# A change to a kernel

A Trainium2 kernel in raw Bass. Each change is traced through the code before it is run; then its result is given, and at the end why.

## The inputs

From the reference program:

~~~python
kernel_name = 'mk_gnn_resnorm_d2_gnn_r64_e0b596'
~~~

The reference program's inputs, by name, type and shape:

~~~text
x: float32 [100000, 32]
src: int32 [25000]
dst: int32 [25000]
edge_attr_16: float32 [25000, 16]
L0_gnn_drone_feat: float32 [64, 16]
L0_gnn_node_W: float32 [64, 32]
L0_gnn_node_b: float32 [64]
L0_gnn_drone_W: float32 [64, 16]
L0_gnn_drone_b: float32 [64]
L0_gnn_convW0: float32 [256, 64]
L0_gnn_att_src0: float32 [4, 64]
L0_gnn_att_dst0: float32 [4, 64]
L0_gnn_convb0: float32 [64]
L0_gnn_ln_g0: float32 [64]
L0_gnn_ln_b0: float32 [64]
L0_gnn_convW1: float32 [256, 64]
L0_gnn_att_src1: float32 [4, 64]
L0_gnn_att_dst1: float32 [4, 64]
L0_gnn_convb1: float32 [64]
L0_gnn_ln_g1: float32 [64]
L0_gnn_ln_b1: float32 [64]
L0_gnn_out_W: float32 [32, 64]
L0_gnn_out_b: float32 [32]
L1_gnn_W_bond: float32 [16, 1024]
L1_gnn_b_bond: float32 [1024]
L1_gnn_W_ih: float32 [96, 32]
L1_gnn_W_hh: float32 [96, 32]
L1_gnn_b_ih: float32 [96]
L1_gnn_b_hh: float32 [96]
~~~

## The kernel

This version passes the check below. Parts that the changes do not touch are left out, as marked.

~~~python
import numpy as np
import concourse.bass as bass
from concourse import mybir
from contextlib import ExitStack
F32 = mybir.dt.float32
I32 = mybir.dt.int32
ALU = mybir.AluOpType
ACT = mybir.ActivationFunctionType
AX = mybir.AxisListType
P = 128
N_NODES, N_EDGES = 100000, 25000
XF, HF, HEADS, BONDF, STEPS = 32, 64, 4, 16, 4
T = -(-N_EDGES // P)
# ... lines 14 to 17 left out
BT = 28
EB = T // BT
QB = BT // 4
PAY = 2 + BONDF
SORT_T, HEAD = 256, 64
MID, LIFT, IDX_BITS = N_NODES // 2, 256, 15
FAR = float(np.finfo(np.float32).max)
EPS = 1e-5
BIG = 1e30
PARTS = [(0, 512), (512, 384)]
# ... lines 28 to 33 stand in the diff
K_JUNK = K_EDGE + T
K_END = K_JUNK + T
W_H0A, W_H0B = 0, P
W_XW = [2 * P, 2 * P + 512]
W_IH = W_XW[1] + 512
W_HH = W_IH + 3 * P
W_COL = W_HH + 3 * P
(C_NODEB, C_DRONEB, C_OUTB, C_BIHR, C_BIHZ, C_BIHN, C_BHHR, C_BHHZ, C_BHHN) = range(9)
C_CONVB, C_G, C_B = [9, 12], [10, 13], [11, 14]
N_COL = 15
W_END = W_COL + N_COL
# ... lines 45 to 49 left out
V_DF = V_DW + P
V_END = V_DF + 1
D_WC = [0, P]
D_OA, D_OB = 2 * P, 3 * P
D_RS, D_RD = [4 * P, 4 * P + 24], [4 * P + 48, 4 * P + 72]
# ... lines 55 to 63 stand in the diff
        def sem(name):
            return ctx.enter_context(nc.semaphore(name))
        def dram(name, shape, dt):
            return nc.dram_tensor(name, shape, dt, kind="Internal").ap()
        lists = dram("lists", (2, HEAD + P * SORT_T), F32)
# ... lines 69 to 74 left out
        ht_dram = [dram(f"ht_dram{l}", (EB, P, QB * 512), F32) for l in range(2)]
        h1d_dram = dram("h1d_dram", (EB, P, QB * 256), F32)
        xs_dram = dram("xs_dram", (P, T * XF), F32)
        xt_dram = dram("xt_dram", (EB, P, QB * 256), F32)
# ... lines 79 to 81 left out
        wt = sb("wt", W_END)
        dv = sb("dv", D_END)
        r1 = sb("r1", T * HF)
        r2 = sb("r2", T * HF)
        r3 = sb("r3", 2 * QB * 512)
        stage = sb("stage", 2 * BT * HF)
        l12 = sb("l12", 12 * T)
# ... lines 89 to 91 left out
        ps = ctx.enter_context(nc.psum_tensor("ps", [P, 8, 512], F32))
        def k(c, n=P):
            return kc[:, c:c + n]
        ident = k(K_ID)
        def col(c):
            return wt[:, W_COL + c:W_COL + c + 1]
        def dcol(c):
            return dv[:, c:c + 1]
# ... lines 100 to 113 left out
        def barrier(eng, who, clear=()):
            ends[who] += 1
            eng.drain().then_inc(phase_ended, 1)
            if who == "sp":
# ... lines 118 to 120 left out
                eng.sem_inc(phase_begins, 1)
            else:
                eng.wait_ge(phase_begins, ends[who])
        def phase_sems(phase, names):
            return [nc.alloc_semaphore(name=f"{phase}_{n}") for n in names.split()]
        def phase_over(sems):
            for s in sems:
                nc.release_semaphore(s)
        def loop(eng, n, body):
            with eng.Fori(0, n // 2) as i:
                body(2 * i, i, 0)
                body(2 * i + 1, i, 1)
            body(n - 1, n // 2, 0)
# ... lines 134 to 142 left out
        x_in, h1_in, agg_in = sem("x_in"), sem("h1_in"), sem("agg_in")
# ... lines 144 to 149 left out
        prep_pe, prep_dve = sem("prep_pe"), sem("prep_dve")
        sentinel_ready = sem("sentinel_ready")
        fl, fl_pe = sem("fl"), sem("fl_pe")
        tl_d, tl_p = sem("tl_d"), sem("tl_p")
        sx, sx_act = sem("sx"), sem("sx_act")
# ... lines 155 to 160 stand in the diff
            sp.dma_start(wt[:], weights).then_inc(ld, 16)
            sp.dma_start(pw, prep).then_inc(ld, 16)
            sp.dma_start(src_t, src.rearrange("(p t) -> p t", t=T)).then_inc(ld_keys, 16)
            sp.dma_start(dst_t, dst.rearrange("(p t) -> p t", t=T)).then_inc(ld_keys, 16)
            sp.dma_start(pay_s[:, :, 2:PAY], attr.rearrange("(p t) c -> p t c", t=T)).then_inc(ld_pay, 16)
# ... lines 166 to 170 left out
        def prep_dve_(dve):
# ... lines 172 to 175 left out
            v.memset(dcol(D_EPS), EPS)
            dve.wait_ge(ld, 48)
            dve.wait_ge(prep_pe, 1)
            v.tensor_tensor(dcol(D_C0), ps[:, 0, 0:1], col(C_NODEB), ALU.add).then_inc(prep_dve, 1)
            dve.wait_ge(prep_dve, 1)
            v.tensor_tensor(dcol(D_C0), dcol(D_C0), col(C_DRONEB), ALU.add)
            for l in range(2):
                v.tensor_single_scalar(dv[:, D_WC[l]:D_WC[l] + P], ps[:, 1 + l, 0:P], 1.0 / HEADS, ALU.mult)
                v.tensor_copy(dv[:, D_RS[l]:D_RS[l] + 24], ps[:, 1 + l, 128:152])
# ... lines 185 to 197 stand in the diff
            mm(ps[:, 0, 0:1], pw[:, V_DW:V_DW + P], pw[:, V_DF:V_DF + 1], start=True, stop=True)
            for l in range(2):
                wh = [pw[:, V_WH[l] + h * P:V_WH[l] + (h + 1) * P] for h in range(HEADS)]
                for h in range(HEADS):
                    mm(ps[:, 1 + l, 0:P], wh[h], k(K_C64), start=h == 0, stop=h == HEADS - 1)
# ... lines 203 to 206 left out
                    mm(ps[:, 1 + l, 152:176], wh[h], pw[:, V_AD1[l] + 24 * h:V_AD1[l] + 24 * h + 24],
                       start=h == 0, stop=False)
                    mm(ps[:, 1 + l, 152:176], wh[h], pw[:, V_AD2[l] + 24 * h:V_AD2[l] + 24 * h + 24],
                       start=False, stop=h == HEADS - 1)
# ... lines 211 to 217 stand in the diff
        W = 2 * SORT_T
        pair = [r3[:, 2 * T + i * W:2 * T + (i + 1) * W] for i in range(2)]
        turn_sign = r3[:, 2 * T + 2 * W:2 * T + 2 * W + 7 * P].rearrange("p (k c) -> p k c", k=7)
        lay_f, lay_i = (r3[:, 3072 + i * 512:3584 + i * 512] for i in range(2))
        lay_i = lay_i.bitcast(I32)
        lay_g, lay_h = (r3[:, 4096 + i * 512:4608 + i * 512].bitcast(I32) for i in range(2))
        odd = r3[:, 5120:5121]
# ... lines 225 to 231 left out
        def sort_start(dve):
# ... lines 233 to 238 left out
            dve.sem_inc(pay_ready, 1)
# ... lines 240 to 244 left out
            chain_dv(dve, v.tensor_single_scalar(keyf, keyf, float(MID), ALU.subtract))
# ... lines 246 to 265 left out
        def sort_dve(dve):
# ... lines 267 to 277 left out
            def turn(sign):
                dve.sem_inc(s_turn, 1)
# ... lines 280 to 300 left out
            dve.sem_inc(lists_sorted, 1)
            dve.sem_inc(s_turn, 1)
# ... lines 303 to 335 left out
        dense_sems = phase_sems("dn", "in0 in1 sh0 sh1 sx0 sx1 tr xt hm h0 z2 s2 v2 l2 r2 f2 a2 h1 z3 s3 t1 t1e v3 l3 r3 f3 a3 "
# ... lines 337 to 340 left out
        phase_over(dense_sems)
        off = [0]
# ... lines 343 to 355 left out
        h2b, sq2, sq3, rs2, rs3 = wides[6:11]
# ... lines 357 to 362 left out
        def blk(ap, b):
            return ap[bass.ds(b, 1)].rearrange("o p f -> (o p) f")
# ... lines 365 to 368 left out
        class At:
# ... lines 370 to 375 left out
            def half(self, d):
# ... lines 377 to 394 left out
        def dense_sp(sp):
            def load(at_, d):
                sp.dma_start(xr[at_.ring(d, 2)], blk(x_blk, at_.block(d))).then_inc(n_in[at_.ring(d, 2)], 16)
            def body(at_):
                if at_.has(3):
                    after(sp, n_tr, at_, 1)
                    load(at_, 3)
                if at_.has(-2):
                    after(sp, n_t1e, at_, -2)
                    sp.dma_start(blk(h1_blk, at_.block(-2)), h1o[at_.ring(-2, 2)]).then_inc(n_sh[at_.ring(-2, 2)], 16)
                if at_.has(-4):
                    after(sp, n_t5e, at_, -4)
                    sp.dma_start(blk(x1_blk, at_.block(-4)), x1o[at_.ring(-4, 2)]).then_inc(n_sx[at_.ring(-4, 2)], 16)
            load(At(0, 0), 0)
            load(At(0, 0), 1)
# ... lines 410 to 413 left out
        def dense_pe(pe):
            mm, tr = nc.tensor.matmul, nc.tensor.transpose
            def body(at_):
                def split(first, weight, data, done):
                    for h in range(2):
                        m = mm(ps[:, first + h, :], weight[h] if isinstance(weight, tuple) else weight,
                               data[:, h * 512:(h + 1) * 512] if data.shape[1] > 512 else data, start=True, stop=True)
                    m.then_inc(done, 1)
                if at_.has(-1):
                    after(pe, n_h0, at_, -1)
                    after(pe, n_f2, at_, -2)
                    split(0, dv[:, D_WC[0]:D_WC[0] + P], hb[at_.ring(-1, 2)], n_z2)
                if at_.has(0):
                    after(pe, n_xt, at_, 0)
                    after(pe, n_t5e, at_, -4)
                    split(6, (wt[:, W_H0A:W_H0A + P], wt[:, W_H0B:W_H0B + P]), xt_b[at_.ring(0, 4)], n_hm)
# ... lines 430 to 436 stand in the diff
                    split(2, dv[:, D_WC[1]:D_WC[1] + P], h1b[at_.ring(-2, 2)], n_z3)
                if at_.has(-3):
                    after(pe, n_h2, at_, -3)
                    after(pe, n_h0, at_, 0)
                    mm(ps[:, 6, :], k(K_C32), xt_b[at_.ring(-3, 4)], start=True, stop=False)
                    mm(ps[:, 6, :], dv[:, D_OA:D_OA + P], h2b[:, 0:512], start=False, stop=False)
                    mm(ps[:, 6, :], dv[:, D_OB:D_OB + P], h2b[:, 512:1024], start=False, stop=True).then_inc(n_x1, 1)
                if at_.has(-2):
                    after(pe, n_l2, at_, -1)
                    for j in range(8):
                        t = tr(ps[:, 4 + j // 4, j % 4 * P:(j % 4 + 1) * P],
                               h1b[at_.ring(-2, 2)][:, j * P:(j + 1) * P], ident)
                    t.then_inc(n_t1, 1)
                if at_.has(-3):
                    after(pe, n_s4, at_, -3)
                    mm(ps[:, 7, :], dv[:, D_J32:D_J32 + P], sq4, start=True, stop=True).then_inc(n_v4, 1)
# ... lines 453 to 459 stand in the diff
                    after(pe, n_l4, at_, -3)
                    for j in range(4):
                        t = tr(ps[:, 7, j * P:(j + 1) * P], xr[at_.ring(1, 2)][:, j * P:(j + 1) * P], ident)
                    t.then_inc(n_tr, 1)
                if at_.has(-3):
                    after(pe, n_f4, at_, -3)
                    for j in range(4):
                        t = tr(ps[:, 6, j * P:(j + 1) * P], rs4[:, j * P:(j + 1) * P], ident)
                    t.then_inc(n_t5, 1)
            dense_rounds(pe, body)
        def dense_act(act):
            a = nc.scalar.activation
            def body(at_):
                def log(out_, in_, ready, at_d, done):
                    after(act, ready, at_, at_d)
                    a(out_, in_, ACT.Ln, bias=dcol(D_EPS)).then_inc(done, 1)
# ... lines 476 to 478 left out
                if at_.has(-1):
                    after(act, n_z2, at_, -1)
                    a(wide(sq2), two(0), ACT.Square, bias=dcol(D_BC[0])).then_inc(n_s2, 1)
                if at_.has(0):
                    after(act, n_hm, at_, 0)
                    after(act, n_h1, at_, -2)
                    a(wide(hb[at_.ring(0, 2)]), two(6), ACT.Identity, bias=dcol(D_C0)).then_inc(n_h0, 1)
                if at_.has(-1):
                    after(act, n_h1, at_, -2)
                    log(wide(rs2), two(4), n_v2, -1, n_l2)
                    power(rs2, n_l2, -1, n_r2)
                if at_.has(-2):
                    after(act, n_z3, at_, -2)
                    a(wide(sq3), two(2), ACT.Square, bias=dcol(D_BC[1])).then_inc(n_s3, 1)
                if at_.has(-3):
                    after(act, n_x1, at_, -3)
                    a(sq4, ps[:, 6, :], ACT.Square, bias=dcol(D_OBC)).then_inc(n_s4, 1)
# ... lines 496 to 501 left out
                if at_.has(1):
                    after(act, n_tr, at_, 1)
                    a(xt_b[at_.ring(1, 4)], ps[:, 7, :], ACT.Identity).then_inc(n_xt, 1)
# ... lines 505 to 508 left out
        def dense_dve(dve):
            v = nc.vector
            def scaled(at_, d, z, bias, rs, rooted, done):
                after(dve, rooted, at_, d)
                v.scalar_tensor_tensor(out=rs, in0=z, scalar=bias, in1=rs, op0=ALU.add, op1=ALU.mult).then_inc(done, 1)
            def shifted(at_, d, l, tn, scaled_, done):
                after(dve, scaled_, at_, d)
                v.tensor_scalar(tn, tn, col(C_G[l]), col(C_B[l]), ALU.mult, ALU.add).then_inc(done, 1)
# ... lines 517 to 519 left out
            def body(at_):
                if at_.has(-4):
                    after(dve, n_t5, at_, -4)
                    if at_.has(-6):
                        dve.wait_ge(n_sx[at_.ring(-4, 2)], 16 * at_.half(-4))
# ... lines 525 to 533 left out
                if at_.has(-2):
                    after(dve, n_t1, at_, -2)
                    if at_.has(-4):
                        dve.wait_ge(n_sh[at_.ring(-2, 2)], 16 * at_.half(-2))
# ... lines 538 to 623 left out
        def carry_pe(pe, kk, reverse=False):
# ... lines 625 to 627 left out
            tr(ps[0:kk, 6, 0:P], end_c[:, 0:kk], ident).then_inc(tl_p, 1)
            ntl["pe_d"] += 1
            pe.wait_ge(tl_d, ntl["pe_d"])
            tr(ps[:, 7, 0:kk], lanes[0:kk, (1 if reverse else 0):(1 if reverse else 0) + P],
               ident[0:kk, 0:kk]).then_inc(tl_p, 1)
            ntl["pe_d"] += 1
        y64 = r1[:].rearrange("p (f t) -> p f t", t=T)
        rows64 = r2[:].rearrange("p (t f) -> p t f", f=HF)
        xg = r1[:].rearrange("p (d t f) -> p d t f", d=2, f=XF)
        SB = BT * XF
        x1rows = r2[:, 0:T * XF].rearrange("p (t f) -> p t f", f=XF)
        stg = [stage[:, s * BT * HF:(s + 1) * BT * HF] for s in range(2)]
        ht = [r3[:, s * QB * 512:(s + 1) * QB * 512].rearrange("p (q h d c) -> p q h d c", q=QB, h=2, d=2)
              for s in range(2)]
        ht_flat = [r3[:, s * QB * 512:(s + 1) * QB * 512] for s in range(2)]
# ... lines 643 to 648 stand in the diff
            s_tr, s_xt, s_hm, s_ht, s_lg, s_l12, s_free, s_st, s_off = sems[4:]
            phase_over(sems)
            ahead_ht = 2 * l
            def sp_(sp):
                def load(b, slot):
                    if l == 0:
                        sp.dma_start(stg[slot].rearrange("p (d c) -> p d c", d=2),
                                     r1[:].rearrange("p (d c) -> p d c", d=2)[:, :, bass.ds(b * SB, SB)])\
                            .then_inc(s_in[slot], 16)
                    else:
                        sp.dma_start(stg[slot], r2[:, bass.ds(b * (BT * HF), BT * HF)])\
                            .then_inc(s_in[slot], 16)
                        sp.dma_start(ht[slot][:, :, :, 1, :],
                                     blk(h1d_dram, b).rearrange("p (q h c) -> p q h c", q=QB, h=2)
                                     ).then_inc(s_inh[slot], 16)
                def body(b, half, slot, ahead=True):
                    if ahead:
                        sp.wait_ge(s_l12, b + 1)
                        sp.sem_inc(s_off, 1)
                        sp.wait_ge((x_in, h1_in)[l], b + 2)
                        load(b + 1, 1 - slot)
                    sp.wait_ge(s_ht, QB * b + QB + ahead_ht)
                    sp.dma_start(blk(ht_dram[l], b), ht_flat[slot]).then_inc(s_st, 16)
                    if l == 0:
                        sp.dma_start(blk(xt_dram, b), xtb[slot]).then_inc(s_st, 16)
                    sp.wait_ge(s_st, (32 - 16 * l) * b + (32 - 16 * l))
                    sp.sem_inc(s_free, 1)
                sp.wait_ge((x_in, h1_in)[l], 1)
                sp.sem_inc(s_free, 2)
                load(0, 0)
                with sp.Fori(0, EB // 2) as i:
                    body(2 * i, i, 0)
                    body(2 * i + 1, i, 1)
                body(EB - 1, EB // 2, 0, ahead=False)
            def pe_(pe):
                mm, tr = nc.tensor.matmul, nc.tensor.transpose
                def body(b, half, slot):
                    pe.wait_ge(s_in[slot], 16 * half + 16)
                    if l == 1:
                        pe.wait_ge(s_inh[slot], 16 * half + 16)
                    def logits(q):
                        pe.wait_ge(s_ht, QB * b + q + 1 + ahead_ht)
# ... lines 691 to 695 left out
                        m.then_inc(s_lg, 1)
                    for q in range(QB):
                        pe.wait_ge((s_xt, s_ht)[l], QB * b + q + 1)
                        if l == 0:
                            tr(ps[:, q % 2, 0:P], stg[slot][:, q * P:(q + 1) * P], ident)
                            tr(ps[:, q % 2, P:2 * P], stg[slot][:, SB + q * P:SB + (q + 1) * P],
                               ident).then_inc(s_tr, 1)
                            pe.wait_ge(s_xt, QB * b + q + 3)
                            rhs = xtb[slot][:, q * 256:(q + 1) * 256]
                            mm(ps[:, 2 + q % 2, 0:256], wt[:, W_H0A:W_H0A + P], rhs, start=True, stop=True)
                            mm(ps[:, 2 + q % 2, 256:512], wt[:, W_H0B:W_H0B + P], rhs,
                               start=True, stop=True).then_inc(s_hm, 1)
                        else:
                            tr(ps[:, q % 2, 0:P], stg[slot][:, (2 * q) * P:(2 * q + 1) * P], ident)
                            tr(ps[:, q % 2, P:2 * P], stg[slot][:, (2 * q + 1) * P:(2 * q + 2) * P],
                               ident).then_inc(s_tr, 1)
# ... lines 712 to 715 left out
            def act_(act):
                a = nc.scalar.activation
                def body(b, half, slot):
                    act.wait_ge(s_free, b + 1)
                    for q in range(QB):
                        act.wait_ge(s_tr, QB * b + q + 1)
                        if l == 0:
                            a(xtb[slot][:, q * 256:(q + 1) * 256], ps[:, q % 2, 0:256],
                              ACT.Identity).then_inc(s_xt, 1)
                            act.wait_ge(s_hm, QB * b + q + 1)
                            a(ht[slot][:, q].rearrange("p h d c -> p (h d c)"), ps[:, 2 + q % 2, :],
                              ACT.Identity, bias=dcol(D_C0)).then_inc(s_ht, 1)
                        else:
                            a(ht[slot][:, q, :, 0, :], ps[:, q % 2, 0:256].rearrange("p (h c) -> p h c", h=2),
                              ACT.Identity).then_inc(s_ht, 1)
                    act.wait_ge(s_lg, QB * b + QB)
                    a(l12v[:, :, bass.ds(b * BT, BT)],
                      ps[:, 4 + slot, 0:12 * BT].rearrange("p (t j) -> p j t", j=12),
                      ACT.Identity).then_inc(s_l12, 1)
                act.sem_inc((s_xt, s_ht)[l], 2)
                act.sem_inc(s_l12, 1)
                loop(act, EB, body)
            return sp_, pe_, act_, sems
        nsx = [0]
        nar = [r2[:, i * HEADS * T:(i + 1) * HEADS * T].rearrange("p (h t) -> p h t", h=HEADS) for i in range(7)]
        def softmax_dve(dve, l):
# ... lines 742 to 782 left out
            dve.sem_inc(sx_act, 1)
# ... lines 784 to 821 left out
        def gat_values(l):
            sems = phase_sems(f"v{l}", "in0 in1 mm pr fd y")
            s_in = sems[0:2]
            s_mm, s_pr, s_fd, s_y = sems[2:]
            phase_over(sems)
            PB = 2 * QB
            def sp_(sp):
                def load(b, slot):
                    sp.dma_start(ht_flat[slot], blk(ht_dram[l], b)).then_inc(s_in[slot], 16)
                def body(b, half, slot):
                    sp.wait_ge(s_y, PB * b + 1)
                    load(b + 1, 1 - slot)
                load(0, 0)
                with sp.Fori(0, EB // 2) as i:
                    body(2 * i, i, 0)
                    body(2 * i + 1, i, 1)
            def pe_(pe):
                mm = nc.tensor.matmul
                def body(b, half, slot):
                    pe.wait_ge(s_in[slot], 16 * half + 16)
                    for j in range(PB):
                        pe.wait_ge(s_pr, PB * b + j + 1)
                        for d in range(2):
                            m = mm(ps[:, 2 * (j % 2) + d, :], ht[slot][:, j // 2, j % 2, d, :],
                                   wt[:, W_XW[l]:W_XW[l] + 512], start=True, stop=True)
                        m.then_inc(s_mm, 1)
                loop(pe, EB, body)
            def dve_(dve):
                v = nc.vector
                def finish(b, j):
                    g = j % 2
                    dve.wait_ge(s_pr, PB * b + j + 3)
                    v.tensor_tensor(fold[g], prod[g][:, 0:512], prod[g][:, 512:1024], ALU.add).then_inc(s_fd, 1)
                    dve.wait_ge(s_fd, PB * b + j + 1)
                    v.tensor_reduce(y64[:, :, bass.ds(b * BT + 2 * j, 2)].rearrange("p f t -> p t f"),
                                    fold[g].rearrange("p (t h f) -> p t f h", t=2, h=HEADS),
                                    AX.X, ALU.add).then_inc(s_y, 1)
                def body(b, half, slot):
                    for j in range(PB):
                        g = j % 2
                        dve.wait_ge(s_mm, PB * b + j + 1)
                        v.tensor_tensor(
                            prod[g].rearrange("p (d u f) -> p d u f", d=2, u=2 * HEADS),
                            ps[:, 2 * g:2 * g + 2, :].rearrange("p d (u f) -> p d u f", u=2 * HEADS),
                            alv[:, :, bass.ds(b * BT + 2 * j, 2), :].rearrange("p d t h -> p d (t h)")
                            .unsqueeze(3).broadcast_to([P, 2, 2 * HEADS, HF]),
                            ALU.mult).then_inc(s_pr, 1)
                        if j:
                            finish(b, j - 1)
                    finish(b, PB - 1)
                dve.sem_inc(s_pr, 2)
                loop(dve, EB, body)
            return sp_, pe_, dve_, sems
        nscn = [0]
        steps = nst[:, 0:16 * T]
        def tile_flags(dve, flag):
            nc.vector.tensor_copy(steps.rearrange("p (i t) -> p i t", t=T),
                                  flag.unsqueeze(1).broadcast_to([P, 16, T])).then_inc(sc, 1)
# ... lines 880 to 893 left out
        def gat_post(l):
            sems = phase_sems(f"p{l}", "in0 in1 sel tmp row tr st z zc sq v sd rs rt re r tn rl hn to oe free dma")
            s_in = sems[0:2]
            (s_sel, s_tmp, s_row, s_tr, s_st, s_z, s_zc, s_sq, s_v, s_sd, s_rs, s_rt, s_re, s_r, s_tn, s_rl,
             s_hn, s_to, s_oe, s_free, s_dma) = sems[2:]
            phase_over(sems)
# ... lines 900 to 906 left out
            def sp_(sp):
                def load(b, slot):
                    if l == 0:
                        sp.dma_start(res[slot].rearrange("p (q h c) -> p q h c", q=QB, h=2),
                                     blk(ht_dram[0], b).rearrange("p (q h d c) -> p q h d c", q=QB, h=2, d=2)
                                     [:, :, :, 1, :]).then_inc(s_in[slot], 16)
                    else:
                        sp.dma_start(res[slot], blk(h1d_dram, b)).then_inc(s_in[slot], 16)
                        sp.dma_start(xin[slot].rearrange("p (q c) -> p q c", q=QB),
                                     blk(xt_dram, b).rearrange("p (q d c) -> p q d c", q=QB, d=2)
                                     [:, :, 1, :]).then_inc(s_in[slot], 16)
                def body(b, half, slot, ahead=True):
                    if ahead:
                        sp.wait_ge(s_oe, NU * b + 2)
                        load(b + 1, 1 - slot)
                    if l == 0:
                        sp.wait_ge(s_hn, NU * b + NU)
                        sp.dma_start(blk(h1d_dram, b), hout[slot]).then_inc(s_dma, 16)
                        sp.wait_ge(s_dma, 16 * b + 16)
                        sp.sem_inc(s_free, 1)
# ... lines 927 to 935 left out
            def pe_(pe):
# ... lines 937 to 996 left out
            def act_(act):
                a = nc.scalar.activation
                def body(b, half, slot):
                    for i, couple in couples:
                        w = NU * b + i
                        def stats(kk):
                            for g, q0, nq in couple:
                                act.wait_ge(s_v, per * w + 2 * kk + g + 1)
                                a(prs[g][:, 0:4 * nq], ps[:, 4 + g, 0:4 * nq], ACT.Sqrt,
                                  bias=dcol(D_EPS)).then_inc(s_sd, 1)
# ... lines 1007 to 1013 left out
                        for g, q0, nq in couple:
                            act.wait_ge(s_z, per * w + g + 1)
                            a(psq[g][:, 0:nq * 256], ps[:, 2 + g, 0:nq * 256], ACT.Square,
                              bias=dcol(D_BC[l])).then_inc(s_sq, 1)
                            a(pzc[g][:, 0:nq * 256], ps[:, 2 + g, 0:nq * 256], ACT.Identity,
                              bias=dcol(D_BC[l])).then_inc(s_zc, 1)
# ... lines 1020 to 1024 left out
                        if l == 1:
                            for g, q0, nq in couple:
                                m = nq * P
                                act.wait_ge(s_z, 2 * w + 2 + g + 1)
                                a(psq[g][:, 0:m], ps[:, 6 + g, 0:m], ACT.Square,
                                  bias=dcol(D_OBC)).then_inc(s_sq, 1)
                                a(pzc[g][:, 0:m], ps[:, 6 + g, 0:m], ACT.Identity,
                                  bias=dcol(D_OBC)).then_inc(s_zc, 1)
                            stats(1)
                loop(act, EB, body)
            def dve_(dve):
# ... lines 1036 to 1083 left out
        off[0] = 0
# ... lines 1085 to 1112 left out
        def dgru_sp(sp):
            def load(t, s):
                sp.dma_start(gxr[s], blk(x1_blk, 3 * t + s)).then_inc(gi[s], 16)
# ... lines 1116 to 1335 left out
        def init_sp(sp):
            def load(b, slot):
                sp.dma_start(stg[slot].rearrange("p (d c) -> p d c", d=2),
                             r1[:].rearrange("p (d c) -> p d c", d=2)[:, :, bass.ds(b * SB, SB)])\
                    .then_inc(mi[slot], 16)
# ... lines 1341 to 1350 left out
            def body(b, half, slot):
                pe.wait_ge(mi[slot], 16 * half + 16)
                pe.wait_ge(mi_cp, 2 * b + 1)
                for d in range(2):
                    for q in range(QB):
                        t = tr(ps[:, 2 * d + q // 4, (q % 4) * P:(q % 4 + 1) * P],
                               stg[slot][:, d * SB + q * P:d * SB + (q + 1) * P], ident)
                t.then_inc(mi_tr, 1)
# ... lines 1359 to 1361 left out
            def body(b, half, slot):
                act.wait_ge(mi_tr, b + 1)
                for o, d in ((hs, 0), (hd, 1)):
                    for p, (c, n) in enumerate(PARTS):
                        last_ = a(o[:, bass.ds(b * SB + c, n)], ps[:, 2 * d + p, 0:n], ACT.Identity)
                last_.then_inc(mi_cp, 2)
# ... lines 1368 to 1370 left out
        mg_mm, mg_v, mg_pr, mg_rd, mg_y = (sem(f"mg_{n}") for n in ("mm", "v", "pr", "rd", "y"))
# ... lines 1372 to 1376 left out
        def msg_sp(sp):
            def load(b, slot):
                sp.dma_start(hq[slot], hd[:, bass.ds(b * SB, SB)]).then_inc(mg[slot], 16)
# ... lines 1380 to 1416 left out
            def body(b, half, slot):
                pe.wait_ge(mg[slot], 16 * half + 16)
                for q in range(QB):
                    msg_pe_group(pe, 0, b, hq[slot], q)
            loop(pe, EB, body)
        def msg_dve(dve):
            def body(b, half, slot):
                for q in range(QB):
                    msg_dve_group(dve, 0, b, q)
# ... lines 1426 to 1445 left out
            def body(b, half, slot):
                dve.wait_ge(r_free, EB * m + b + 1)
                form_rows(dve, b, slot, r_tmp, r_row, EB * m)
# ... lines 1449 to 1452 left out
        def rows_sp(sp, m):
            def body(b, half, slot):
                sp.wait_ge(r_row, EB * m + b + 1)
                sp.dma_start(agg_tab[0:EP, :].rearrange("(p t) f -> p (t f)", t=T)
                             [:, bass.ds(b * SB, SB)], ering[slot]).then_inc(r_st, 16)
                sp.wait_ge(r_st, 16 * EB * m + 16 * b + 16)
                sp.sem_inc(r_free, 1)
            loop(sp, EB, body)
            sp.sem_inc(agg_stored, 1)
# ... lines 1462 to 1485 left out
        def srcgru_act(act, m):
            s = es
            a = nc.scalar.activation
            def body(b, half, slot):
                for p, (c, n) in enumerate(PARTS):
                    w = 2 * EB * m + 2 * b + p
                    act.wait_ge(s["tr"], w + 1)
                    a(e_at[p], ps[:, 4 * p + 3, 0:n], ACT.Identity).then_inc(s["at"], 1)
                for p, (c, n) in enumerate(PARTS):
                    w = 2 * EB * m + 2 * b + p
                    act.wait_ge(s["mm"], 4 * w + 1)
                    a(e_r[p], ps[:, 4 * p, 0:n], ACT.Sigmoid, bias=dcol(D_BR)).then_inc(s["rz"], 1)
                    act.wait_ge(s["mm"], 4 * w + 2)
                    a(e_z[p], ps[:, 4 * p + 1, 0:n], ACT.Sigmoid, bias=dcol(D_BZ)).then_inc(s["rz"], 1)
                for p, (c, n) in enumerate(PARTS):
                    act.wait_ge(s["u"], 2 * EB * m + 2 * b + p + 1)
                    a(e_n[p], e_u[p], ACT.Tanh, bias=col(C_BIHN)).then_inc(s["n"], 1)
# ... lines 1503 to 1512 left out
        def new_state(dve, s, w, p, old, new, dc):
            v = nc.vector
            dve.wait_ge(s["n"], w + 1)
            v.tensor_tensor(e_d[p], old, e_n[p], ALU.subtract).then_inc(s["dc"], 1)
# ... lines 1517 to 1521 left out
        def srcgru_dve(dve, m):
            def body(b, half, slot):
                form_rows(dve, b, slot, es["tmp"], es["row"], EB * m)
                for p in range(2):
                    new_input(dve, es, 2 * EB * m + 2 * b + p, p, 4 * p + 2, 4 * p + 3,
                              6 * EB * m + 6 * b + p + 1)
                for p, (c, n) in enumerate(PARTS):
                    h = hs[:, bass.ds(b * SB + c, n)]
                    new_state(dve, es, 2 * EB * m + 2 * b + p, p, h, h, 6 * EB * m + 6 * b + 2 * p + 3)
            if m == 0:
                dve.sem_inc(es["h"], 2)
            loop(dve, EB, body)
        ed = {n: sem(f"d_{n}") for n in ("in0", "in1", "tr", "at", "mm", "rz", "u", "n", "dc", "h", "st", "free")}
        fring = [stage[:, (2 + s) * SB:(3 + s) * SB] for s in range(2)]
        def dst_sp(sp, m):
            s = ed
            def load(b, slot):
                sp.wait_ge(agg_in, EB * m + b + 1)
                sp.dma_start(fring[slot], ag[:, bass.ds(b * SB, SB)]).then_inc(s[f"in{slot}"], 16)
            def body(b, slot, ahead=True):
                sp.wait_ge(s["h"], 2 * EB * m + 2 * b + 4)
                sp.dma_start(hd[:, bass.ds(b * SB, SB)], hq[slot]).then_inc(s["st"], 16)
                sp.wait_ge(s["st"], 16 * EB * m + 16 * b + 16)
                sp.sem_inc(s["free"], 1)
                if ahead:
                    load(b + 2, slot)
# ... lines 1548 to 1556 left out
            def body(b, half, slot):
                before = gru(b, half, slot)
                for q in range(QB):
                    if before[q]:
                        before[q]()
                    msg(b - 1, 1 - slot, q)
# ... lines 1563 to 1570 left out
        def dst_pe(pe, m):
            s = ed
            mm, tr = nc.tensor.matmul, nc.tensor.transpose
            def gru(b, half, slot):
                def parts(p):
# ... lines 1576 to 1578 left out
                    def turn():
                        if p == 0:
                            pe.wait_ge(s[f"in{slot}"], 16 * (4 - slot) * m + 16 * half + 16)
# ... lines 1582 to 1601 left out
        def dst_act(act, m):
            s = ed
            a = nc.scalar.activation
            def body(b, half, slot):
                for p, (c, n) in enumerate(PARTS):
                    w = 2 * EB * m + 2 * b + p
                    act.wait_ge(s["tr"], w + 1)
                    a(e_at[p], ps[:, 0, 0:n], ACT.Identity).then_inc(s["at"], 1)
                    act.wait_ge(s["mm"], 4 * w + 1)
                    a(e_r[p], ps[:, 0, 0:n], ACT.Sigmoid, bias=dcol(D_BR)).then_inc(s["rz"], 1)
                    act.wait_ge(s["mm"], 4 * w + 2)
                    a(e_z[p], ps[:, 1, 0:n], ACT.Sigmoid, bias=dcol(D_BZ)).then_inc(s["rz"], 1)
                    act.wait_ge(s["u"], w + 2)
                    a(e_n[p], e_u[p], ACT.Tanh, bias=col(C_BIHN)).then_inc(s["n"], 1)
            loop(act, EB, body)
        def dst_dve(dve, m):
            s = ed
            def gru(b, half, slot):
                def parts(p):
# ... lines 1621 to 1624 left out
                    def second():
                        if p == 0:
                            dve.wait_ge(s["free"], EB * m + b + 1)
# ... lines 1628 to 1630 left out
            if m == 0:
                dve.sem_inc(s["u"], 1)
                dve.sem_inc(s["h"], 2)
                dve.sem_inc(s["free"], 2)
# ... lines 1635 to 1648 left out
        def final_pe(pe):
            mm, tr = nc.tensor.matmul, nc.tensor.transpose
            def body(b, half, slot):
                for p, (c, n) in enumerate(PARTS):
                    w = 2 * b + p
                    pe.wait_ge(fs["y"], w + 1)
                    mm(ps[:, 4 * p, 0:n], k(K_C32), e_u[p], start=True, stop=True).then_inc(fs["c"], 1)
# ... lines 1656 to 1662 left out
                for p, (c, n) in enumerate(PARTS):
                    pe.wait_ge(fs["rs"], 2 * b + p + 1)
                    tr(ps[0:n // XF, 4 * p + 1, P:2 * P], f_rs[p], ident).then_inc(fs["rt"], 1)
# ... lines 1666 to 1678 left out
            loop(pe, EB, body)
        def final_act(act):
            a = nc.scalar.activation
            def body(b, half, slot):
                for p, (c, n) in enumerate(PARTS):
                    act.wait_ge(fs["c"], 2 * b + p + 1)
                    a(e_z[p], ps[:, 4 * p, 0:n], ACT.Square).then_inc(fs["sq"], 1)
                    a(e_r[p], ps[:, 4 * p, 0:n], ACT.Identity).then_inc(fs["zc"], 1)
                for p, (c, n) in enumerate(PARTS):
                    act.wait_ge(fs["v"], 2 * b + p + 1)
                    a(f_rs[p], ps[:, 4 * p + 1, 0:n // XF], ACT.Sqrt, bias=dcol(D_EPS)).then_inc(fs["sd"], 1)
                for p, (c, n) in enumerate(PARTS):
                    act.wait_ge(fs["rt"], 2 * b + p + 1)
                    a(f_rt[p], ps[0:n // XF, 4 * p + 1, P:2 * P], ACT.Identity).then_inc(fs["re"], 1)
            loop(act, EB, body)
        def final_dve(dve):
            v = nc.vector
            def body(b, half, slot):
                for p, (c, n) in enumerate(PARTS):
                    v.tensor_tensor(e_u[p], x1s[:, bass.ds(b * SB + c, n)], hs[:, bass.ds(b * SB + c, n)],
                                    ALU.add).then_inc(fs["y"], 1)
                for p, (c, n) in enumerate(PARTS):
# ... lines 1701 to 1703 left out
                for p, (c, n) in enumerate(PARTS):
# ... lines 1705 to 1708 left out
                for p, (c, n) in enumerate(PARTS):
                    dve.wait_ge(fs["to"], 2 * b + p + 1)
                    v.tensor_copy(fin_rows[:, bass.ds(b * SB + c, n)], ps[:, 4 * p + 2, 0:n])\
                        .then_inc(fs["oe"], 1)
                dve.wait_ge(fs["oe"], 2 * b + 2)
# ... lines 1714 to 1720 stand in the diff
        @block.sync
        def _(sp):
            prep_sp(sp)
            barrier(sp, "sp")
            sp.wait_ge(pay_ready, 1)
# ... lines 1726 to 1728 left out
            sp.sem_inc(dense_done, 1)
            barrier(sp, "sp", dense_sems)
            for log, val, post in ((log0, val0, post0), (log1, val1, post1)):
                log[0](sp)
                barrier(sp, "sp", log[-1])
# ... lines 1734 to 1738 left out
            barrier(sp, "sp", gru_sems)
# ... lines 1740 to 1787 left out
        def _(act):
# ... lines 1789 to 1791 left out
            for l, (log, val, post) in enumerate(((log0, val0, post0), (log1, val1, post1))):
                log[2](act)
# ... lines 1794 to 1811 left out
        def _(dve):
            prep_dve_(dve)
            barrier(dve, "dve")
            sort_dve(dve)
            dense_dve(dve)
# ... lines 1817 to 1822 stand in the diff
                if l == 0:
                    flags_dve(dve, 1)
                tile_flags(dve, ns_f)
                barrier(dve, "dve")
                scan_y(dve, HF)
# ... lines 1828 to 1849 left out
        def _(pool):
            def scatter(table, index, rows, done):
                for t in range(T):
                    nc.gpsimd.indirect_dma_start(table, bass.IndirectOffsetOnAxis(ap=index(t), axis=0),
                                                 rows(t), None).then_inc(done, 16)
            def gather(rows, table, index, done):
                for t in range(T):
                    nc.gpsimd.indirect_dma_start(rows(t), None, table,
                                                 bass.IndirectOffsetOnAxis(ap=index(t), axis=0)).then_inc(done, 16)
            def scatter_blocks(table, index, rows, done, before):
                for t in range(T):
                    if t % BT == 0:
                        pool.wait_ge(rows_ready, before + t // BT + 1)
# ... lines 1863 to 1865 left out
            def gather_blocks(parts, arrived):
                for t in range(T + 1):
                    if t == T or (t > BT and t % BT == 4):
                        b = (t - 1) // BT if t == T else t // BT - 1
                        pool.wait_ge((got_even, got_odd)[b % 2], counts[b % 2])
                        pool.sem_inc(arrived, 1)
                    if t == T:
                        break
                    for rows, table, index in parts:
                        nc.gpsimd.indirect_dma_start(
                            rows(t), None, table, bass.IndirectOffsetOnAxis(ap=index(t), axis=0)
                        ).then_inc((got_even, got_odd)[t // BT % 2], 16)
# ... lines 1878 to 1984 left out
~~~

## The check

Each version is built for the chip and then run in the instruction-level simulator with its race detector on. The run must end, and the outputs must be finite and agree with the reference within bounds. A version can fail by a data race, a semaphore race, a deadlock, NaN or inf, wrong values, a read of memory that it has not written, or a refusal by the build. The simulator fills memory that was never written with NaN and refuses most reads of bytes that still belong to an earlier tile.

## Change 1, to the kernel above

~~~diff
--- before.py
+++ after.py
@@ -28,6 +28,7 @@
 UNITS = [(0, 2), (2, 2), (4, 2), (6, 1)]
 ALL = 16 * T
 K_ID, K_C64, K_C32 = (i * P for i in range(3))
+K_J64 = 3 * P
 K_J2, K_J4 = 4 * P, 4 * P + 2
 K_IOTA = 4 * P + 6
 K_EDGE = K_IOTA + 512
@@ -55,9 +56,10 @@
 D_C0 = 4 * P + 96
 D_BC = [D_C0 + 1, D_C0 + 2]
 D_OBC, D_EPS, D_BR, D_BZ, D_NBZ = D_C0 + 3, D_C0 + 4, D_C0 + 5, D_C0 + 6, D_C0 + 7
-D_J64 = D_C0 + 8
-D_J32 = D_J64 + P
-D_END = D_J32 + P
+D_J32 = D_C0 + 8
+D_XL = [D_J32 + P, D_J32 + P + 48]
+D_LC = D_J32 + P + 96
+D_END = D_LC + 24
 def build(nc, x, src, dst, attr, consts, weights, prep, bondw, sel, out):
     ctx = ExitStack()
     with ctx:
@@ -155,6 +157,7 @@
         sc = sem("sc")
         pw = r1[:, 0:V_END]
         fill = alpha[:, 0:128]
+        h0t = r3[:, 2 * T:2 * T + 2 * P]
         pos_fill = alpha[:, 128:128 + NP // P].bitcast(I32)
         def prep_sp(sp):
             sp.dma_start(kc[:], consts).then_inc(ld, 16)
@@ -185,13 +188,16 @@
                 v.tensor_copy(dv[:, D_RD[l]:D_RD[l] + 24], ps[:, 1 + l, 152:176])
                 v.tensor_copy(dcol(D_BC[l]), ps[:, 1 + l, 176:177])
             v.tensor_copy(dv[:, D_OA:D_OA + 2 * P], ps[:, 3, 0:2 * P])
-            v.tensor_tensor(dv[:, D_J64:D_J64 + P], ident, k(K_C64), ALU.subtract)
+            v.tensor_copy(h0t, ps[:, 4, 0:2 * P])
+            v.tensor_tensor(k(K_J64), ident, k(K_C64), ALU.subtract)
             v.tensor_tensor(dv[:, D_J32:D_J32 + P], ident, k(K_C32), ALU.subtract)
             v.tensor_copy(dcol(D_OBC), ps[:, 3, 256:257])
             v.tensor_tensor(dcol(D_BR), col(C_BIHR), col(C_BHHR), ALU.add)
             v.tensor_tensor(dcol(D_BZ), col(C_BIHZ), col(C_BHHZ), ALU.add).then_inc(prep_dve, 1)
             dve.wait_ge(prep_dve, 2)
-            v.tensor_single_scalar(dcol(D_NBZ), dcol(D_BZ), -1.0, ALU.mult)
+            v.tensor_single_scalar(dcol(D_NBZ), dcol(D_BZ), -1.0, ALU.mult).then_inc(prep_dve, 1)
+            dve.wait_ge(prep_pe, 2)
+            v.tensor_copy(dv[:, D_XL[0]:D_XL[0] + 120], ps[:, 5, 0:120])
         def prep_pe_(pe):
             mm = nc.tensor.matmul
             pe.wait_ge(ld, 48)
@@ -211,7 +217,19 @@
                 mm(ps[:, 1 + l, 176:177], k(K_C64), col(C_CONVB[l]), start=True, stop=True)
             mm(ps[:, 3, 0:P], pw[:, V_OA:V_OA + P], k(K_C32), start=True, stop=True)
             mm(ps[:, 3, P:2 * P], pw[:, V_OB:V_OB + P], k(K_C32), start=True, stop=True)
-            mm(ps[:, 3, 256:257], k(K_C32), col(C_OUTB), start=True, stop=True).then_inc(prep_pe, 1)
+            mm(ps[:, 3, 256:257], k(K_C32), col(C_OUTB), start=True, stop=True)
+            for h in range(2):
+                w = nc.tensor.transpose(ps[:, 4, h * P:(h + 1) * P],
+                                        wt[:, (W_H0A, W_H0B)[h]:(W_H0A, W_H0B)[h] + P], ident)
+            w.then_inc(prep_pe, 1)
+            pe.wait_ge(prep_dve, 3)
+            for d, r in ((0, D_RS[0]), (1, D_RD[0])):
+                for h in range(2):
+                    mm(ps[:, 5, 48 * d + 24 * h:48 * d + 24 * h + 24], h0t[:, h * P:(h + 1) * P], dv[:, r:r + 24],
+                       start=True, stop=True)
+            c0 = dcol(D_C0).broadcast_to([P, P])
+            mm(ps[:, 5, 96:120], c0, dv[:, D_RS[0]:D_RS[0] + 24], start=True, stop=False)
+            mm(ps[:, 5, 96:120], c0, dv[:, D_RD[0]:D_RD[0] + 24], start=False, stop=True).then_inc(prep_pe, 1)
         src_t, dst_t = r3[:, 0:T].bitcast(I32), r3[:, T:2 * T].bitcast(I32)
         pay_s = nst[:].rearrange("p (t c) -> p t c", c=PAY)
         pay_si = nst[:].bitcast(I32).rearrange("p (t c) -> p t c", c=PAY)
@@ -430,7 +448,7 @@
                 if at_.has(-1):
                     after(pe, n_s2, at_, -1)
                     after(pe, n_l3, at_, -3)
-                    split(4, dv[:, D_J64:D_J64 + P], sq2, n_v2)
+                    split(4, k(K_J64), sq2, n_v2)
                 if at_.has(-2):
                     after(pe, n_h1, at_, -2)
                     after(pe, n_f3, at_, -3)
@@ -453,7 +471,7 @@
                 if at_.has(-2):
                     after(pe, n_s3, at_, -2)
                     after(pe, n_t1e, at_, -2)
-                    split(4, dv[:, D_J64:D_J64 + P], sq3, n_v3)
+                    split(4, k(K_J64), sq3, n_v3)
                 if at_.has(1):
                     pe.wait_ge(n_in[at_.ring(1, 2)], 16 * at_.half(1) + 16)
                     after(pe, n_h0, at_, 0)
@@ -643,6 +661,88 @@
         xtb = [r2[:, s * QB * 256:(s + 1) * QB * 256] for s in range(2)]
         l12v = l12[:].rearrange("p (j t) -> p j t", j=12)
         alv = alpha[:].rearrange("p (d t h) -> p d t h", d=2, h=HEADS)
+        def gat_logits0():
+            sems = phase_sems("g0", "in0 in1 tr xt hm ht lg l12 free st off")
+            s_in = sems[0:2]
+            s_tr, s_xt, s_hm, s_ht, s_lg, s_l12, s_free, s_st, s_off = sems[2:]
+            phase_over(sems)
+            COUPLES = [(0, 2), (2, 2), (4, 2), (6, 1)]
+            NC = len(COUPLES)
+            def sp_(sp):
+                def load(b, slot):
+                    sp.dma_start(stg[slot].rearrange("p (d c) -> p d c", d=2),
+                                 r1[:].rearrange("p (d c) -> p d c", d=2)[:, :, bass.ds(b * SB, SB)])\
+                        .then_inc(s_in[slot], 16)
+                def body(b, half, slot, ahead=True):
+                    if ahead:
+                        sp.wait_ge(s_tr, NC * b + 1)
+                        sp.sem_inc(s_off, 1)
+                        sp.wait_ge(x_in, b + 2)
+                        load(b + 1, 1 - slot)
+                    sp.wait_ge(s_ht, NC * b + NC)
+                    sp.dma_start(blk(ht_dram[0], b), ht_flat[slot]).then_inc(s_st, 16)
+                    sp.dma_start(blk(xt_dram, b), xtb[slot]).then_inc(s_st, 16)
+                    sp.wait_ge(s_st, 32 * b + 32)
+                    sp.sem_inc(s_free, 1)
+                sp.wait_ge(x_in, 1)
+                sp.sem_inc(s_free, 2)
+                load(0, 0)
+                with sp.Fori(0, EB // 2) as i:
+                    body(2 * i, i, 0)
+                    body(2 * i + 1, i, 1)
+                body(EB - 1, EB // 2, 0, ahead=False)
+            def pe_(pe):
+                mm, tr = nc.tensor.matmul, nc.tensor.transpose
+                def body(b, half, slot):
+                    pe.wait_ge(s_in[slot], 16 * half + 16)
+                    for c, (q0, nq) in enumerate(COUPLES):
+                        w, g = NC * b + c, c % 2
+                        pe.wait_ge(s_xt, w + 1)
+                        for q in range(nq):
+                            for d in range(2):
+                                t = tr(ps[:, g, (2 * q + d) * P:(2 * q + d + 1) * P],
+                                       stg[slot][:, d * SB + (q0 + q) * P:d * SB + (q0 + q + 1) * P], ident)
+                        t.then_inc(s_tr, 1)
+                        pe.wait_ge(s_xt, w + 3)
+                        pe.wait_ge(s_ht, w + 1)
+                        rhs = xtb[slot][:, q0 * 256:(q0 + nq) * 256]
+                        for h in range(2):
+                            m = mm(ps[:, 2 + 2 * g + h, 0:nq * 256], wt[:, (W_H0A, W_H0B)[h]:(W_H0A, W_H0B)[h] + P],
+                                   rhs, start=True, stop=True)
+                        m.then_inc(s_hm, 1)
+                        if c == 0:
+                            pe.wait_ge(s_l12, b + 1)
+                        for q in range(q0, q0 + nq):
+                            for d in range(2):
+                                m = mm(ps[:, 6 + slot, 48 * q:48 * q + 48],
+                                       xtb[slot][:, q * 256 + d * P:q * 256 + (d + 1) * P],
+                                       dv[:, D_XL[d]:D_XL[d] + 48], start=d == 0, stop=d == 1)
+                    m.then_inc(s_lg, 1)
+                loop(pe, EB, body)
+            def act_(act):
+                a = nc.scalar.activation
+                def body(b, half, slot):
+                    act.wait_ge(s_free, b + 1)
+                    for c, (q0, nq) in enumerate(COUPLES):
+                        w, g = NC * b + c, c % 2
+                        act.wait_ge(s_tr, w + 1)
+                        a(xtb[slot][:, q0 * 256:(q0 + nq) * 256], ps[:, g, 0:nq * 256], ACT.Identity).then_inc(s_xt, 1)
+                        act.wait_ge(s_hm, w + 1)
+                        a(ht[slot][:, q0:q0 + nq].rearrange("p q h d c -> p h q (d c)"),
+                          ps[:, 2 + 2 * g:4 + 2 * g, 0:nq * 256].rearrange("p h (q e) -> p h q e", q=nq),
+                          ACT.Identity, bias=dcol(D_C0)).then_inc(s_ht, 1)
+                act.sem_inc(s_xt, 2)
+                act.sem_inc(s_ht, 2)
+                loop(act, EB, body)
+            def dve_(dve):
+                def body(b, half, slot):
+                    dve.wait_ge(s_lg, b + 1)
+                    nc.vector.tensor_tensor(
+                        l12v[:, :, bass.ds(b * BT, BT)], ps[:, 6 + slot, 0:12 * BT].rearrange("p (t j) -> p j t", j=12),
+                        dv[:, D_LC:D_LC + 12].unsqueeze(2).broadcast_to([P, 12, BT]), ALU.add).then_inc(s_l12, 1)
+                dve.sem_inc(s_l12, 2)
+                loop(dve, EB, body)
+            return sp_, pe_, act_, dve_, sems
         def gat_logits(l):
             sems = phase_sems(f"g{l}", "in0 in1 inh0 inh1 tr xt hm ht lg l12 free st off")
             s_in, s_inh = sems[0:2], sems[2:4]
@@ -1714,7 +1814,7 @@
                 dve.sem_inc(rows_ready, 1)
             dve.wait_ge(fs["ld"], 32)
             loop(dve, EB, body)
-        log0, log1 = gat_logits(0), gat_logits(1)
+        log0, log1 = gat_logits0(), gat_logits(1)
         val0, val1 = gat_values(0), gat_values(1)
         post0, post1 = gat_post(0), gat_post(1)
         block = ctx.enter_context(nc.Block())
@@ -1817,6 +1917,8 @@
             barrier(dve, "dve")
             flags_dve(dve, 0)
             for l, (log, val, post) in enumerate(((log0, val0, post0), (log1, val1, post1))):
+                if l == 0:
+                    log[3](dve)
                 barrier(dve, "dve")
                 softmax_dve(dve, l)
                 val[2](dve)
~~~

### Trace

1. The diff, hunk by hunk.
   - `K_J64 = 3 * P`: names kc columns 384..511.
   - dv layout: D_J64 goes. D_J32 = D_C0+8, D_XL is two runs of 48, D_LC is 24, and D_END becomes D_C0+256 (it was D_C0+264).
   - `h0t`: r3 columns 392..647 (T = 196).
   - prep_dve_: copies bank 4 into h0t, writes J64 into kc, adds a third prep_dve increment, waits prep_pe 2, and copies bank 5 into dv.
   - prep_pe_: two transposes into bank 4, six matmuls into bank 5, a wait on prep_dve 3, and a second prep_pe increment.
   - dense_pe: two stationary operands become `k(K_J64)`.
   - `gat_logits0`: new SP, PE, ACT and DVE bodies with 11 semaphores; banks 0..7, stage, r2 (xtb), r3 (ht), l12.
   - `log0 = gat_logits0()`, and DVE calls `log[3](dve)` for l = 0 after flags_dve.

2. Does the dv layout overlap? D_XL covers D_J32+P .. +95, D_LC covers +96..+119, and `D_END = D_LC + 24`. The copy of 120 columns from D_XL[0] fills exactly both. kc columns 384..511 lie between K_C32 (256..383) and K_J2 (512), so the name collides with no printed K_ name. DVE writes them after `ld` 48. Clean.

3. Prep handshake. PE increments prep_pe to 1 on the second transpose, after all the bank 0..4 writes. DVE increments prep_dve on the first add (1), on D_BZ (2) and on D_NBZ (3). PE waits for 3 before it reads h0t, D_RS[0], D_RD[0] and D_C0, all written earlier by DVE. The Trainium skill calls the VectorE queue strict FIFO, so the third completion comes after those writes. PE then raises prep_pe to 2, and DVE copies bank 5. Neither side waits for something the other issues later: no cycle.

4. Bank 5 arithmetic. Columns 48d+24h hold (h0t_h)^T @ R, which is W_h @ R. Each of these groups is a single start/stop matmul. Columns 96..119 take a start matmul followed at once by an accumulating one, with nothing between to clear the bits. The stationary `c0` repeats one column 128 times, giving the bias on every partition. `ps[:, 4, ...]` holds 256 fp32 and fits a bank. The algebra matches x^T(W R) + c0^T(RS+RD). The lines tying source to RS in the old logits are left out.

5. Semaphore unpacking in gat_logits0: the names give 11. `sems[2:]` has 9 entries for 9 names. `log[-1]` is still sems, and `log[3]` is called only when l = 0, where it is dve_. Closed.

6. PE and ACT on banks 0/1. ACT seeds `act.sem_inc(s_xt, 2)`. For w = 0, PE needs s_xt 1, which is met. Before the matmul it needs w+3 = 3, the first real xtb copy. For w = 2, bank 0 again, it needs 3, so copy 0 has left the bank. Middle w = 14 needs 15 before its transposes, i.e. 13 copies (0..12), and bank 0's last user was 12. Correct.

7. Banks 2..5. ACT also seeds `act.sem_inc(s_ht, 2)`. PE waits `pe.wait_ge(s_ht, w + 1)`: w = 2 needs 3, so ht copy 0 is out of banks 2 and 3. Last w = 27 needs 28, i.e. 26 copies (0..25), and w = 25 was the previous user of banks 4 and 5. This side accounts for the seed of 2 correctly.

8. Banks 6/7. DVE seeds s_l12 with 2, and PE waits b+1 at c = 0. b = 2 needs 3, so the DVE read of block 0 is finished. Columns reach 48*6+48 = 336 = 12*28. The two matmuls of each group are adjacent. DVE reads at s_lg b+1. The bodies of flags_dve and of the PE block are left out, so neither flags' use of these banks nor its order on PE can be judged here.

9. ACT's ht copy: PSUM operand [P, 2, nq, 256] over two banks; output strides are 256 for h, 512 for q and 1 for (d c). This agrees with layout `(q h d c)`. The last couple has nq = 1 and 256 columns per bank.

10. SP: does its store wait count the seed? It says `sp.wait_ge(s_ht, NC * b + NC)` and then stores `ht_flat[slot]` and `xtb[slot]`. For b = 0 the threshold is 4. s_ht starts at 2, becomes 3 after couple 0, and reaches 4 after couple 1. Couples 2 (q 4,5) and 3 (q 6) of ht[0] have not been copied then; completion of couple 3 gives s_ht 6.

11. Could the old code have had the same slack? It waited `QB * b + QB + ahead_ht` with ahead_ht = 2*l. For l = 0 it seeded s_xt only (`act.sem_inc((s_xt, s_ht)[l], 2)`), so the total was exact. For l = 1 the +2 was present. The new code seeds s_ht for layer 0 and drops the +2.

12. Does another SP line close the gap? Before the store come `s_tr >= NC*b+1`, which only proves the first couple's transposes, and `x_in >= b+2`, a gather count unrelated to ACT. In the last block `ahead=False` removes even those: for b = 6, SP needs s_ht 28, which is copy 26 of 28, while couples 2 and 3 of that block are still being written. s_free is incremented by SP itself after the store and orders only later blocks. Nothing closes it.

13. Consequence: the DMA reads r3 columns 4*1024..7167 of slot 0's range (within its first 3584 columns: q 4..6, columns 2048..3583) while ACT writes those bytes; the column range is corrected here to 2048..3583. xtb columns 1024..1791 in r2 are likewise read against ACT's Identity writes. Both are unordered accesses to the same SBUF bytes. ht_dram and xt_dram may also receive stale data, which would give wrong values later.

14. Remaining: `load(b + 1, 1 - slot)` after s_tr 4b+1 overwrites the stage slot last read in block b-1, whose transposes precede on PE. xtb[slot] reuse waits s_free b+1 (store b-2 done) and s_tr, which follows PE's logits reads. Both hold.

15. Weighing: the missing 2 in SP's s_ht wait leaves the stores unordered with ACT's last two couples in every block, on every schedule. No wait grows from it, so a deadlock does not come first. Wrong values would follow only after the race is met. The forecast is a data race in the layer-0 logits phase, at block 0.

Verdict before the run: it fails with a data race (chance of passing: 3 in 100).

### Result

The version failed with a data race.

~~~text
RaceCondition: Single-core race (core 0)
READ(r2) without proper synchronization with prior op WRITE(r2) which is Activation instruction #544, but this READ is only synchronized with Activation instructions through #543. The current op is SDMA packets on HWDGE queue of SP (qSPDynamicHW) engines 0,1,2,3,4,5,6,7,8,9,10,11,12,13,14,15 (#160 on engine 0).
Prior Instruction I-7898 : ACT Activation wait:S[g0_tr]>=R[Activation_tmp_7895] out=[dt.float32@r2_set+1024:[[12544, 128], [1, 512]]] in=[dt.float32@ps_set:[[4096, 128], [1, 512]], 0, 1, 0] func=ActivationFunctionType.Identity  update:S[g0_xt]++1
Current Instruction I-332 :  SP DMACopy out=[dt.float32@xt_dram_set:R[SP_tmp_330][[1792, 128], [1, 1792]], R64[SP_bcreg1_lo:SP_bcreg1_hi]] in=[dt.float32@r2_set:[[12544, 128], [1, 1792]], R64[SP_bcreg1_lo:SP_bcreg1_hi]] queue=qSPDynamicHW mode=Copy oob_is_err=True cce_op=AluOpType.bypass single_packet=False ant_dge_precooked=True  update:S[g0_st]+=16
~~~

## Trying a fix

Step 10 found it. The READ is the `xt_dram` store of `xtb[0]`; Activation #544 writes `r2` at 1024, width 512: couple 2 of `xtb[0]`. Synchronization only through #543 matches block 0's threshold 4, met after couple 1. SP must count the seed of 2.

~~~diff
--- before.py
+++ after.py
@@ -680,5 +680,5 @@
                         sp.wait_ge(x_in, b + 2)
                         load(b + 1, 1 - slot)
-                    sp.wait_ge(s_ht, NC * b + NC)
+                    sp.wait_ge(s_ht, NC * b + NC + 2)
                     sp.dma_start(blk(ht_dram[0], b), ht_flat[slot]).then_inc(s_st, 16)
                     sp.dma_start(blk(xt_dram, b), xtb[slot]).then_inc(s_st, 16)
~~~

Block 0 now waits for 6, the seed plus four `ht` copies. The last such copy follows the last `xtb` copy through `s_xt` and `s_hm`, so both stores are covered. Block 6 needs 30, exactly 28 + 2, so the wait is reachable. The remaining risks are later uses of banks 6 and 7, and hidden numerical faults; the printed counts otherwise agree. Chance of passing: 88 in 100.

The patched version passed the check.

The run confirms that counting ACT's seed of 2 removes the race and that the seven blocks finish with outputs within bounds; the patched version was not run on a chip. The patch cures the fault. It gives up the overlap of a block's stores with its last two couples, which was unsafe, and keeps the whole change. No other printed wait on `s_ht` in `gat_logits0` needs mending: PE's `w + 1` already counts the seed.

## Why change 1 failed

The deciding rule comes from the code: a threshold that means "this block is finished" must include the seed. Before the change layer 0 seeded `s_xt` and left `s_ht` at zero, so its store wait was exact, and layer 1 added its seed through `ahead_ht`.

The preceding `ht_dram` store had the same gap; the message does not name it. A chip would be harmed too. The Trainium skill's DMA page says that DMA engines do not wait on semaphores and that the issuing sequencer does, so the store could send stale `xtb` or `ht` bytes to DRAM.

The trace in hindsight. Steps 10 to 12 decided it, and they hold. The message confirms the `xtb` half of step 13 for couple 2; it does not name couple 3's columns 1536..1791, and the `ht` half follows from the code alone. The first `r3` range in step 13, columns 4*1024..7167, is false: it lies in slot 1's half, and the step itself replaces it with 2048..3583. The patched version's pass also bears out, for the simulator, what the trace says of the prep handshake, the dv layout and the bank reuse, whose lines it leaves unchanged. Step 8 left open `flags_dve` and the PE block, which are not printed; the pass shows no conflict there.

To carry over. When a rewritten producer seeds a semaphore for its ring's first passes, recount every wait on that semaphore, including the storing engine's: each threshold that means "this block is finished" must add the seed, unless another wait already orders the access after the block's last write.
